# Three graph layers and an edge layer over 64 graphs

A Trainium2 kernel in raw Bass, and a series of changes to it. Each change is traced through the code, then its result is given.

The kernel carries 64 graphs of 128 nodes through three graph layers in 16 groups of four, then through an edge layer graph by graph. In the layer phase trip t works on group t of layer 0, group t - 1 of layer 1 and group t - 2 of layer 2; the edge phase takes 16 chunks of eight neighbours per graph. The sync engine loads and stores, the tensor engine multiplies and transposes into eight PSUM banks, the scalar engine copies banks out and evaluates activations, the vector engine sums and normalises, and gpsimd adds residuals and takes powers. Dependences, also between two instructions of one engine, are ordered by a semaphore increment on the producer, or on a later instruction of its queue, and a counted wait before the consumer; matmuls that accumulate into one bank rely on the tensor engine's program order. SBUF buffers such as `x_all` are fixed allocations that each group or graph updates in place.

## The inputs

The reference program's inputs, by name, type and shape:

~~~text
x: float32 [64, 128, 128]
adj: float32 [64, 128, 128]
L0_gnn_W: float32 [128, 256]
L0_gnn_b: float32 [128]
L1_gnn_W: float32 [128, 128]
L1_gnn_a: float32 [256]
L2_gnn_weight: float32 [128, 128]
L2_gnn_bias: float32 [128]
L3_gnn_W1: float32 [256, 128]
L3_gnn_b1: float32 [128]
L3_gnn_W2: float32 [128, 128]
L3_gnn_b2: float32 [128]
L3_gnn_gamma: float32 [128]
L3_gnn_beta: float32 [128]
~~~

## The kernel

This version passes the check below.

~~~python
from contextlib import ExitStack
import concourse.bass as bass
from concourse import mybir
F32 = mybir.dt.float32
BF16 = mybir.dt.bfloat16
ALU = mybir.AluOpType
ACT = mybir.ActivationFunctionType
AX = mybir.AxisListType
EPS = 1e-5
SLOPE = 0.2
def graph_layers_kernel(nc, x, adj, w0, b0, w1, a1, w2, b2, e_w1, e_b1, e_w2, e_b2, e_gamma, e_beta, out):
    GRAPHS, N, D = x.shape
    P = 128
    assert N == P and D == P
    G = 4
    GROUPS = GRAPHS // G
    GW = G * P
    J = 8
    CHUNKS = P // J
    BANK = 4
    WIDE = 3
    HR = 4
    AHEAD = 2
    ZSLOT = [c % 3 for c in range(CHUNKS - 1)] + [1]
    def previous(slots, c):
        for back in range(1, CHUNKS + 1):
            if slots[(c - back) % CHUNKS] == slots[c]:
                return (0 if c - back >= 0 else 1), (c - back) % CHUNKS
    with ExitStack() as ctx:
        def sb(name, shape, dt=F32):
            return ctx.enter_context(nc.sbuf_tensor(name, shape, dt))
        def sem(name):
            return ctx.enter_context(nc.semaphore(name))
        adj_all = sb("adj_all", [P, GRAPHS, P])
        x_all = sb("x_all", [P, GRAPHS, P])
        aT_all = sb("aT_all", [P, GRAPHS, P])
        bT_all = sb("bT_all", [P, GRAPHS, P])
        ident = sb("ident", [P, P])
        ones16 = sb("ones16", [P, P], BF16)
        w0_sb = sb("w0_sb", [P, 2 * P])
        w0T = sb("w0T", [P, 2, P])
        w1_sb = sb("w1_sb", [P, P])
        a1B = sb("a1B", [P, 2 * P])
        u = sb("u", [P, 2])
        u_dstB = sb("u_dstB", [P, P])
        w2_sb = sb("w2_sb", [P, P])
        b2B = sb("b2B", [P, P])
        e_w1_sb = sb("e_w1_sb", [P, 2, P])
        e_b1_sb = sb("e_b1_sb", [P, 1])
        e_w2_sb = sb("e_w2_sb", [P, P])
        w2c = sb("w2c", [P, P])
        rowB = sb("rowB", [P, 2, P])
        rowT = sb("rowT", [P, 2, P])
        rowH = sb("rowH", [P, 3, 2, P], BF16)
        bias16 = sb("bias16", [P, 2, BANK, P], BF16)
        gammaB = sb("gammaB", [P, P])
        betaB = sb("betaB", [P, P])
        mean_c = sb("mean_c", [P, 2])
        eps_c = sb("eps_c", [P, 1])
        half_c = sb("half_c", [P, G])
        xq = sb("xq", [P, G, P])
        adjq = sb("adjq", [P, G, P])
        xT = sb("xT", [P, G, P])
        proj = sb("proj", [P, G, P])
        y0 = sb("y0", [P, G, P])
        x1T = sb("x1T", [P, G, P])
        h1 = sb("h1", [P, G, P])
        att = sb("att", [P, G, P])
        attT = sb("attT", [P, G, P])
        y1 = sb("y1", [P, G, P])
        x2T = sb("x2T", [P, G, P])
        adjr = sb("adjr", [P, G, P])
        adjT = sb("adjT", [P, G, P])
        supp = sb("supp", [P, G, P])
        y2 = sb("y2", [P, G, P])
        x2b = sb("x2b", [P, G, P])
        x3T = sb("x3T", [P, G, P])
        deg = sb("deg", [P, GRAPHS])
        rdeg = sb("rdeg", [P, G])
        dis = sb("dis", [P, GRAPHS])
        dtmp = sb("dtmp", [P, 3, G])
        src = sb("src", [P, G])
        soft = sb("soft", [P, 5, G])
        lnst = [sb(f"lnst{k}", [P, G, 6]) for k in range(3)]
        lnmv = [sb(f"lnmv{k}", [P, G, 2]) for k in range(3)]
        lnve = [sb(f"lnve{k}", [P, G]) for k in range(3)]
        lnrs = [sb(f"lnrs{k}", [P, G]) for k in range(3)]
        hid = sb("hid", [P, HR, J, P])
        sq = sb("sq", [P, 2, WIDE, P])
        junk = sb("junk", [P, J - WIDE, P])
        ss = sb("ss", [P, 2, J])
        sd = sb("sd", [P, 2, J])
        rs = sb("rs", [P, 2, J])
        wt = sb("wt", [P, 2, J])
        acc = sb("acc", [P, 2, P])
        fin = sb("fin", [P, 3, P])
        carrier = sb("carrier", [P, 2])
        fst = sb("fst", [P, 6])
        fmv = sb("fmv", [P, 2])
        fsd = sb("fsd", [P, 2])
        res = sb("res", [P, P])
        bank = [ctx.enter_context(nc.psum_tensor(f"bank{k}", [P, 512], F32)) for k in range(8)]
        def graphs_of(k):
            return bank[k][:, :].rearrange("p (g n) -> p g n", g=G)
        def per_graph(t):
            return t[:, :].unsqueeze(2).to_broadcast([P, G, P])
        s_w = sem("weights_loaded")
        s_cst = sem("constants_set")
        s_wT = sem("w0_transposed")
        s_set = sem("setup_step")
        s_wready = sem("weights_ready")
        s_xq = sem("x_group_loaded")
        s_aq = sem("adj_group_loaded")
        s_r = sem("adj_again_loaded")
        s_all = sem("kept_inputs_loaded")
        s_xt = sem("xT_in_psum")
        s_xte = sem("xT_ready")
        s_xp = sem("self_and_neighbour_products")
        s_pe = sem("proj_ready")
        s_ag = sem("aggregated_in_psum")
        s_d0 = sem("vector_L0_step")
        s_rs = [sem(f"rsqrt_ready{k}") for k in range(3)]
        s_ve = [sem(f"variance_ready{k}") for k in range(3)]
        s_ds = sem("degree_shifted")
        s_dp = sem("degree_power")
        s_dis = sem("dis_ready")
        s_x1 = sem("x1_ready")
        s_x1k = sem("x1_kept")
        s_x1t = sem("x1T_in_psum")
        s_x1e = sem("x1T_ready")
        s_h = sem("h_and_scores_in_psum")
        s_he = sem("h_ready")
        s_src = sem("src_score_ready")
        s_d1 = sem("vector_L1_step")
        s_nm = sem("scores_ready")
        s_ex = sem("exp_ready")
        s_att = sem("attention_ready")
        s_at = sem("attention_T_in_psum")
        s_ate = sem("attention_T_ready")
        s_mh = sem("attended_in_psum")
        s_rl = sem("attended_relu_ready")
        s_xr = sem("x1_plus_relu_ready")
        s_x2 = sem("x2_ready")
        s_x2k = sem("x2_kept")
        s_x2t = sem("x2T_in_psum")
        s_x2e = sem("x2T_ready")
        s_tr = sem("adjT_in_psum")
        s_tre = sem("adjT_ready")
        s_su = sem("support_in_psum")
        s_sue = sem("support_ready")
        s_xb = sem("x2_plus_bias_ready")
        s_cv = sem("convolved_in_psum")
        s_d2 = sem("vector_L2_step")
        s_x3 = sem("x3_ready")
        s_x3t = sem("x3T_in_psum")
        s_x3e = sem("x3T_ready")
        s_ab = sem("a_and_b_in_psum")
        s_abe = sem("a_and_b_ready")
        s_x3b = sem("residual_ready")
        s_bt = sem("beta_times_degree")
        s_pre = sem("sums_ready")
        s_hid = sem("hidden_ready")
        s_z = sem("z_bank_ready")
        s_sq = sem("squares_ready")
        s_red = sem("squares_summed")
        s_ac = sem("accumulated_squares")
        s_sd = sem("deviation_ready")
        s_wk = sem("weight_step")
        s_acc = sem("z_accumulated")
        s_fin = sem("finish_step")
        s_fsd = sem("finish_deviation")
        s_res = sem("result_ready")
        s_out = sem("result_stored")
        def cols(t, q):
            return t[:, bass.ds(q * G, G), :]
        block = ctx.enter_context(nc.Block())
        @block.sync
        def _(sp):
            def row(ap):
                return ap.rearrange("(a n) -> a n", a=1).to_broadcast([P, ap.shape[0]])
            for dst, s in ((w0_sb[:, :], w0), (w1_sb[:, :], w1), (w2_sb[:, :], w2),
                           (e_w1_sb[:, :, :], e_w1.rearrange("(t h) k -> h t k", t=2)),
                           (e_w2_sb[:, :], e_w2), (e_b1_sb[:, :], e_b1.rearrange("(k a) -> k a", a=1)),
                           (a1B[:, :], row(a1)), (b2B[:, :], row(b2)), (gammaB[:, :], row(e_gamma)),
                           (betaB[:, :], row(e_beta)), (rowB[:, 0, :], row(b0)), (rowB[:, 1, :], row(e_b2))):
                sp.dma_start(dst, s).then_inc(s_w, 16)
            def group(t, q):
                return t[bass.ds(q * G, G), :, :].rearrange("g n d -> n g d")
            def kept(q):
                sp.wait_ge(s_all, q * 32)
                sp.dma_start(cols(x_all, q), group(x, q)).then_inc(s_all, 16)
                sp.dma_start(cols(adj_all, q), group(adj, q)).then_inc(s_all, 16)
            def for_l0(q):
                sp.wait_ge(s_xq, q * 16)
                sp.wait_ge(s_xt, q)
                sp.dma_start(xq[:, :, :], group(x, q)).then_inc(s_xq, 16)
                sp.wait_ge(s_aq, q * 16)
                sp.wait_ge(s_ag, q)
                sp.dma_start(adjq[:, :, :], group(adj, q)).then_inc(s_aq, 16)
            def for_l2(q):
                sp.wait_ge(s_r, q * 16)
                sp.wait_ge(s_tr, q)
                sp.dma_start(adjr[:, :, :], group(adj, q)).then_inc(s_r, 16)
            for_l0(0)
            kept(0)
            with sp.Fori(1, GROUPS) as q:
                kept(q)
                for_l0(q)
                for_l2(q - 1)
            for_l2(GROUPS - 1)
            with sp.Fori(0, GRAPHS) as b:
                sp.wait_ge(s_res, b + 1)
                sp.dma_start(out[bass.ds(b, 1), :, :].rearrange("g n d -> n (g d)"), res[:, :]).then_inc(s_out, 16)
            sp.wait_ge(s_out, 16 * GRAPHS)
        @block.tensor
        def _(pe):
            def transposes(k, source):
                for g in range(G):
                    last = nc.tensor.transpose(bank[k][:, g * P:(g + 1) * P], source[:, g, :], ident[:, :])
                return last
            pe.wait_ge(s_w, 16 * 12)
            pe.wait_ge(s_cst, 1)
            nc.tensor.transpose(bank[0][:, 0:P], w0_sb[:, 0:P], ident[:, :])
            nc.tensor.transpose(bank[0][:, P:2 * P], w0_sb[:, P:2 * P], ident[:, :]).then_inc(s_wT, 1)
            pe.wait_ge(s_wready, 1)
            def l0_transpose(q):
                pe.wait_ge(s_xq, (q + 1) * 16)
                pe.wait_ge(s_x1e, q)
                transposes(0, xq).then_inc(s_xt, 1)
            def l0_project(q):
                pe.wait_ge(s_xte, q + 1)
                pe.wait_ge(s_ve[0], q)
                nc.tensor.matmul(bank[1][:, :], ones16[:, :], bias16[:, 0, :, :], start=True, stop=False,
                                 skip_group_check=True)
                for g in range(G):
                    nc.tensor.matmul(bank[1][:, g * P:(g + 1) * P], xT[:, g, :], w0T[:, 0, :],
                                     start=False, stop=(g == G - 1), skip_group_check=True)
                for g in range(G):
                    last = nc.tensor.matmul(bank[2][:, g * P:(g + 1) * P], xT[:, g, :], w0T[:, 1, :],
                                            start=True, stop=True)
                last.then_inc(s_xp, 1)
            def l0_aggregate(q):
                pe.wait_ge(s_aq, (q + 1) * 16)
                pe.wait_ge(s_pe, q + 1)
                for g in range(G):
                    last = nc.tensor.matmul(bank[2][:, g * P:(g + 1) * P], adjq[:, g, :], proj[:, g, :],
                                            start=True, stop=True)
                last.then_inc(s_ag, 1)
            def l0_x1T(q):
                pe.wait_ge(s_x1, q + 1)
                transposes(0, y0).then_inc(s_x1t, 1)
            def l1_scores(q):
                pe.wait_ge(s_x1e, q + 1)
                pe.wait_ge(s_d1, q)
                for g in range(G):
                    nc.tensor.matmul(bank[3][:, g * P:(g + 1) * P], x1T[:, g, :], w1_sb[:, :], start=True, stop=True)
                pe.wait_ge(s_ate, q)
                nc.tensor.matmul(bank[4][:, :], u_dstB[:, :], x1T[:, :, :], start=True, stop=True)
                pe.wait_ge(s_x2e, q)
                for g in range(G):
                    last = nc.tensor.matmul(bank[5][:, 2 * g:2 * g + 2], x1T[:, g, :], u[:, 0:2],
                                            start=True, stop=True)
                last.then_inc(s_h, 1)
            def l1_transpose(q):
                pe.wait_ge(s_att, q + 1)
                transposes(4, att).then_inc(s_at, 1)
            def l1_attend(q):
                pe.wait_ge(s_ate, q + 1)
                pe.wait_ge(s_he, q + 1)
                for g in range(G):
                    last = nc.tensor.matmul(bank[3][:, g * P:(g + 1) * P], attT[:, g, :], h1[:, g, :],
                                            start=True, stop=True)
                last.then_inc(s_mh, 1)
            def l1_x2T(q):
                pe.wait_ge(s_x2, q + 1)
                transposes(5, y1).then_inc(s_x2t, 1)
            def l2_adjT(q):
                pe.wait_ge(s_r, (q + 1) * 16)
                pe.wait_ge(s_abe, q)
                transposes(6, adjr).then_inc(s_tr, 1)
            def l2_support(q):
                pe.wait_ge(s_x2e, q + 1)
                for g in range(G):
                    last = nc.tensor.matmul(bank[7][:, g * P:(g + 1) * P], x2T[:, g, :], w2_sb[:, :],
                                            start=True, stop=True)
                last.then_inc(s_su, 1)
            def l2_convolve(q):
                pe.wait_ge(s_tre, q + 1)
                pe.wait_ge(s_sue, q + 1)
                for g in range(G):
                    last = nc.tensor.matmul(bank[6][:, g * P:(g + 1) * P], adjT[:, g, :], supp[:, g, :],
                                            start=True, stop=True)
                last.then_inc(s_cv, 1)
            def l2_x3T(q):
                pe.wait_ge(s_x3, q + 1)
                transposes(7, y2).then_inc(s_x3t, 1)
            def l3_inputs(q):
                pe.wait_ge(s_x3e, q + 1)
                nc.tensor.matmul(bank[6][:, :], e_w1_sb[:, 0, :], x3T[:, :, :], start=True, stop=True)
                nc.tensor.matmul(bank[7][:, :], e_w1_sb[:, 1, :], x3T[:, :, :], start=True, stop=True)\
                    .then_inc(s_ab, 1)
            def layers(t, l0, l1, l2):
                if l2: l2_adjT(t - 2)
                if l0: l0_transpose(t)
                if l1: l1_scores(t - 1)
                if l2: l2_support(t - 2)
                if l0: l0_project(t)
                if l2: l2_convolve(t - 2)
                if l1: l1_transpose(t - 1)
                if l0: l0_aggregate(t)
                if l1: l1_attend(t - 1)
                if l2: l2_x3T(t - 2)
                if l2: l3_inputs(t - 2)
                if l0: l0_x1T(t)
                if l1: l1_x2T(t - 1)
            layers(0, True, False, False)
            layers(1, True, True, False)
            with pe.Fori(2, GROUPS) as t:
                layers(t, True, True, True)
            layers(GROUPS, False, True, True)
            layers(GROUPS + 1, False, False, True)
            pe.wait_ge(s_abe, GROUPS)
            pe.wait_ge(s_ve[0], GROUPS)
            pe.wait_ge(s_d1, GROUPS)
            def edge_graph(b, first):
                for c in range(CHUNKS):
                    pe.wait_ge(s_hid, b * CHUNKS + c + 1)
                    back, last_c = previous(ZSLOT, c)
                    for half in range(J // BANK):
                        if not (first and back):
                            pe.wait_ge(s_acc, (b - back) * P + last_c * J + (half + 1) * BANK)
                        z = bank[2 * ZSLOT[c] + half]
                        nc.tensor.matmul(z[:, :], ones16[:, :], bias16[:, 1, :, :], start=True, stop=False,
                                         skip_group_check=True)
                        for m in range(BANK):
                            last = nc.tensor.matmul(z[:, m * P:(m + 1) * P], hid[:, c % HR, half * BANK + m, :],
                                                    w2c[:, :], start=False, stop=(m == BANK - 1),
                                                    skip_group_check=True)
                        last.then_inc(s_z, 1)
            edge_graph(0, True)
            with pe.Fori(1, GRAPHS) as b:
                edge_graph(b, False)
        @block.scalar
        def _(act):
            def copy_bank(dst, k):
                return nc.scalar.activation(dst, graphs_of(k), ACT.Copy)
            act.wait_ge(s_wT, 1)
            nc.scalar.activation(w0T[:, :, :], bank[0][:, 0:2 * P].rearrange("p (t n) -> p t n", t=2), ACT.Copy)\
                .then_inc(s_set, 1)
            def l0_xT(q):
                act.wait_ge(s_xt, q + 1)
                act.wait_ge(s_xp, q)
                copy_bank(xT[:, :, :], 0).then_inc(s_xte, 1)
            def l0_proj(q):
                act.wait_ge(s_xp, q + 1)
                act.wait_ge(s_ag, q)
                copy_bank(proj[:, :, :], 2).then_inc(s_pe, 1)
            def l0_x1T(q):
                act.wait_ge(s_x1t, q + 1)
                act.wait_ge(s_h, q)
                copy_bank(x1T[:, :, :], 0).then_inc(s_x1e, 1)
            def l1_h(q):
                act.wait_ge(s_h, q + 1)
                act.wait_ge(s_att, q)
                nc.scalar.activation(src[:, :], bank[5][:, 0:2 * G].rearrange("p (g t) -> p g t", t=2)[:, :, 0],
                                     ACT.Copy).then_inc(s_src, 1)
                act.wait_ge(s_mh, q)
                copy_bank(h1[:, :, :], 3).then_inc(s_he, 1)
            def l1_exp(q):
                act.wait_ge(s_nm, q + 1)
                for g in range(G):
                    last = nc.scalar.activation(att[:, g, :], att[:, g, :], ACT.Exp, bias=soft[:, 1, g:g + 1],
                                                accum_out=soft[:, 2, g:g + 1])
                last.then_inc(s_ex, 1)
            def l1_attT(q):
                act.wait_ge(s_at, q + 1)
                act.wait_ge(s_mh, q)
                copy_bank(attT[:, :, :], 4).then_inc(s_ate, 1)
            def l1_relu(q):
                act.wait_ge(s_mh, q + 1)
                act.wait_ge(s_x2t, q)
                nc.scalar.activation(y1[:, :, :], graphs_of(3), ACT.Relu, scale=1.0 - SLOPE).then_inc(s_rl, 1)
            def l1_x2T(q):
                act.wait_ge(s_x2t, q + 1)
                act.wait_ge(s_su, q)
                copy_bank(x2T[:, :, :], 5).then_inc(s_x2e, 1)
            def l2_adjT(q):
                act.wait_ge(s_tr, q + 1)
                act.wait_ge(s_cv, q)
                copy_bank(adjT[:, :, :], 6).then_inc(s_tre, 1)
            def l2_support(q):
                act.wait_ge(s_su, q + 1)
                act.wait_ge(s_dis, q + 1)
                act.wait_ge(s_d2, 2 * q)
                for g in range(G):
                    last = nc.scalar.activation(supp[:, g, :], bank[7][:, g * P:(g + 1) * P], ACT.Copy,
                                                scale=dis[:, bass.ds(q * G + g, 1)])
                last.then_inc(s_sue, 1)
            def l2_x3T(q):
                act.wait_ge(s_x3t, q + 1)
                act.wait_ge(s_ab, q)
                copy_bank(x3T[:, :, :], 7).then_inc(s_x3e, 1)
            def l3_inputs(q):
                act.wait_ge(s_ab, q + 1)
                nc.scalar.activation(cols(aT_all, q), graphs_of(6), ACT.Identity, bias=e_b1_sb[:, 0:1])
                copy_bank(cols(bT_all, q), 7).then_inc(s_abe, 1)
            def layers(t, l0, l1, l2):
                if l2: l2_adjT(t - 2)
                if l0: l0_xT(t)
                if l1: l1_h(t - 1)
                if l2: l2_support(t - 2)
                if l0: l0_proj(t)
                if l1: l1_exp(t - 1)
                if l1: l1_attT(t - 1)
                if l1: l1_relu(t - 1)
                if l2: l2_x3T(t - 2)
                if l2: l3_inputs(t - 2)
                if l0: l0_x1T(t)
                if l1: l1_x2T(t - 1)
            layers(0, True, False, False)
            layers(1, True, True, False)
            with act.Fori(2, GROUPS) as t:
                layers(t, True, True, True)
            layers(GROUPS, False, True, True)
            layers(GROUPS + 1, False, False, True)
            def relu(g, c):
                act.wait_ge(s_pre, g + 1)
                nc.scalar.activation(hid[:, c % HR, :, :], hid[:, c % HR, :, :], ACT.Relu).then_inc(s_hid, 1)
            def squares(g, c):
                slot = c % 2
                act.wait_ge(s_z, 2 * g + 1)
                z = bank[2 * ZSLOT[c]][:, :].rearrange("p (m l) -> p m l", m=BANK)
                nc.scalar.activation(sq[:, slot, :, :], z[:, 0:WIDE, :], ACT.Square).then_inc(s_sq, 1)
                for m in range(WIDE, J):
                    if m == BANK:
                        act.wait_ge(s_z, 2 * g + 2)
                    z = bank[2 * ZSLOT[c] + m // BANK][:, (m % BANK) * P:(m % BANK + 1) * P]
                    last = nc.scalar.activation(junk[:, m - WIDE, :], z, ACT.Square, accum_out=ss[:, slot, m:m + 1])
                last.then_inc(s_ac, 1)
            def deviation(g, c):
                slot = c % 2
                act.wait_ge(s_red, g + 1)
                act.wait_ge(s_ac, g + 1)
                nc.scalar.activation(sd[:, slot, :], ss[:, slot, :], ACT.Sqrt, bias=eps_c[:, 0:1], scale=1.0 / P)\
                    .then_inc(s_sd, 1)
            def finish_deviation(b):
                act.wait_ge(s_fin, 5 * b + 5)
                nc.scalar.activation(fsd[:, 0:1], fmv[:, 1:2], ACT.Sqrt, bias=eps_c[:, 0:1]).then_inc(s_fsd, 1)
            def edge_graph(b, first, last):
                for c in range(CHUNKS):
                    g = b * CHUNKS + c
                    squares(g, c)
                    if not (last and c + AHEAD >= CHUNKS):
                        relu(g + AHEAD, c + AHEAD)
                    deviation(g, c)
                    if c == 7 and not first:
                        finish_deviation(b - 1)
            for c in range(AHEAD):
                relu(c, c)
            edge_graph(0, True, False)
            with act.Fori(1, GRAPHS - 1) as b:
                edge_graph(b, False, False)
            edge_graph(GRAPHS - 1, False, True)
            finish_deviation(GRAPHS - 1)
        @block.gpsimd
        def _(pool):
            nc.gpsimd.memset(ident[:, :], 0.0).then_inc(s_set, 1)
            nc.gpsimd.memset(half_c[:, :], -0.5).then_inc(s_set, 1)
            nc.gpsimd.memset(eps_c[:, :], EPS).then_inc(s_set, 1)
            nc.gpsimd.memset(ones16[:, :], 1.0).then_inc(s_set, 1)
            nc.gpsimd.memset(bias16[:, :, :, :], 0.0).then_inc(s_set, 1)
            pool.wait_ge(s_set, 5)
            nc.gpsimd.affine_select(out=ident[:, :], in_=ident[:, :], compare_op=ALU.not_equal, fill=1.0,
                                    base=0, pattern=[[-1, P]], channel_multiplier=1).then_inc(s_cst, 1)
            def rsqrt(k, q):
                pool.wait_ge(s_ve[k], q + 1)
                nc.gpsimd.tensor_tensor(lnrs[k][:, :], lnve[k][:, :], half_c[:, :], ALU.pow).then_inc(s_rs[k], 1)
            def degree(q):
                pool.wait_ge(s_ds, q + 1)
                nc.gpsimd.tensor_tensor(dtmp[:, 2, :], dtmp[:, 1, :], half_c[:, :], ALU.pow).then_inc(s_dp, 1)
            def l1_residual(q):
                pool.wait_ge(s_rl, q + 1)
                pool.wait_ge(s_x1k, q + 1)
                nc.gpsimd.tensor_tensor(y1[:, :, :], y1[:, :, :], cols(x_all, q), ALU.add).then_inc(s_xr, 1)
            def l2_bias(q):
                pool.wait_ge(s_x2k, q + 1)
                pool.wait_ge(s_d2, 2 * q)
                nc.gpsimd.tensor_tensor(x2b[:, :, :], cols(x_all, q),
                                        b2B[:, :].unsqueeze(1).to_broadcast([P, G, P]), ALU.add).then_inc(s_xb, 1)
            pool.wait_ge(s_wready, 1)
            def layers(t, l0, l1, l2):
                if l2: l2_bias(t - 2)
                if l0: degree(t)
                if l1: l1_residual(t - 1)
                if l2: rsqrt(2, t - 2)
                if l0: rsqrt(0, t)
                if l1: rsqrt(1, t - 1)
            layers(0, True, False, False)
            layers(1, True, True, False)
            with pool.Fori(2, GROUPS) as t:
                layers(t, True, True, True)
            layers(GROUPS, False, True, True)
            layers(GROUPS + 1, False, False, True)
            def sums(b, c, first):
                if not (first and c < HR):
                    pool.wait_ge(s_z, 2 * (b * CHUNKS + c - HR + 1))
                nc.gpsimd.tensor_tensor(hid[:, c % HR, :, :],
                                        aT_all[:, bass.ds(b, 1), :].to_broadcast([P, J, P]),
                                        bT_all[:, bass.ds(b, 1), c * J:(c + 1) * J].rearrange("p g j -> p (g j)")
                                        .unsqueeze(2).to_broadcast([P, J, P]), ALU.add).then_inc(s_pre, 1)
            pool.wait_ge(s_abe, GROUPS)
            for c in range(CHUNKS):
                sums(0, c, True)
            with pool.Fori(1, GRAPHS) as b:
                for c in range(CHUNKS):
                    sums(b, c, False)
        @block.vector
        def _(dve):
            steps = [0]
            s_v = sem("vector_setup")
            def step(ins):
                steps[0] += 1
                ins.then_inc(s_v, 1)
                dve.wait_ge(s_v, steps[0])
            dve.wait_ge(s_w, 16 * 12)
            dve.wait_ge(s_cst, 1)
            step(nc.vector.memset(carrier[:, :], 0.0))
            for t in range(2):
                step(nc.vector.tensor_tensor_reduce(junk[:, 0, :], w1_sb[:, :], a1B[:, t * P:(t + 1) * P], 1.0, 0.0,
                                                    ALU.mult, ALU.add, u[:, t:t + 1]))
            step(nc.vector.tensor_copy(u_dstB[:, :], u[:, 1:2].to_broadcast([P, P])))
            step(nc.vector.tensor_reduce(mean_c[:, 0:1], e_w2_sb[:, :], AX.X, ALU.add))
            step(nc.vector.tensor_reduce(mean_c[:, 1:2], rowB[:, 1, :], AX.X, ALU.add))
            step(nc.vector.tensor_scalar(mean_c[:, :], mean_c[:, :], 1.0 / P, None, ALU.mult))
            step(nc.vector.tensor_scalar(w2c[:, :], e_w2_sb[:, :], mean_c[:, 0:1], None, ALU.subtract))
            step(nc.vector.tensor_scalar(rowB[:, 1, :], rowB[:, 1, :], mean_c[:, 1:2], None, ALU.subtract))
            rest = rowB
            for k in range(3):
                step(nc.vector.tensor_copy(rowH[:, k, :, :], rest[:, :, :]))
                step(nc.vector.tensor_tensor(rowT[:, :, :], rest[:, :, :], rowH[:, k, :, :], ALU.subtract))
                rest = rowT
                row = slice(32 * k, 32 * k + 1)
                for t in range(2):
                    step(nc.vector.tensor_copy(bias16[row, t, :, :],
                                               rowH[row, k, t, :].unsqueeze(1).to_broadcast([1, BANK, P])))
            dve.wait_ge(s_set, 6)
            step(nc.vector.tensor_copy(mean_c[:, :], u[:, :]))
            nc.vector.tensor_copy(mean_c[:, :], u[:, :]).then_inc(s_wready, 1)
            def norm_stats(k, y, q):
                for g in range(G):
                    last = nc.vector.bn_stats(lnst[k][:, g, :], y[:, g, :])
                last.then_inc(s_ln[k], 1)
                wait_apart(s_ln[k], 2 * q + 1)
                for g in range(G):
                    last = nc.vector.bn_aggr(lnmv[k][:, g, :], lnst[k][:, g, :])
                last.then_inc(s_ln[k], 1)
                dve.wait_ge(s_ln[k], 2 * q + 2)
                nc.vector.tensor_scalar(lnve[k][:, :], lnmv[k][:, :, 1], EPS, None, ALU.add).then_inc(s_ve[k], 1)
            def wait_apart(s, count):
                dve.wait_ge(s, count)
                nc.vector.tensor_copy(carrier[:, 1:2], carrier[:, 0:1])
            s_ln = [sem(f"norm_step{k}") for k in range(3)]
            def normalise(k, y, q, done):
                dve.wait_ge(s_rs[k], q + 1)
                for g in range(G):
                    last = nc.vector.tensor_scalar(y[:, g, :], y[:, g, :], lnmv[k][:, g, 0:1], lnrs[k][:, g:g + 1],
                                                   ALU.subtract, ALU.mult)
                last.then_inc(done, 1)
            def l0_degree(q):
                dve.wait_ge(s_all, (q + 1) * 32)
                d = deg[:, bass.ds(q * G, G)]
                nc.vector.tensor_reduce(d, cols(adj_all, q), AX.X, ALU.add).then_inc(s_dg, 1)
                dve.wait_ge(s_dg, 3 * q + 1)
                nc.vector.tensor_scalar(dtmp[:, 0, :], d, 1.0, 0.0, ALU.add, ALU.is_equal).then_inc(s_dg, 1)
                nc.vector.reciprocal(rdeg[:, :], d)
                dve.wait_ge(s_dg, 3 * q + 2)
                nc.vector.scalar_tensor_tensor(out=dtmp[:, 1, :], in0=d, scalar=1.0, in1=dtmp[:, 0, :],
                                               op0=ALU.add, op1=ALU.add).then_inc(s_ds, 1)
                nc.vector.tensor_scalar(dtmp[:, 0, :], dtmp[:, 0, :], -1.0, 1.0, ALU.mult, ALU.add)\
                    .then_inc(s_dg, 1)
            s_dg = sem("degree_step")
            def l0_dis(q):
                dve.wait_ge(s_dp, q + 1)
                dve.wait_ge(s_dg, 3 * q + 3)
                nc.vector.tensor_tensor(dis[:, bass.ds(q * G, G)], dtmp[:, 2, :], dtmp[:, 0, :], ALU.mult)\
                    .then_inc(s_dis, 1)
            def l0_sum(q):
                dve.wait_ge(s_ag, q + 1)
                dve.wait_ge(s_x1t, q)
                nc.vector.tensor_tensor(y0[:, :, :], graphs_of(2), per_graph(rdeg), ALU.mult).then_inc(s_d0, 1)
                dve.wait_ge(s_d0, 3 * q + 1)
                nc.vector.tensor_tensor(y0[:, :, :], graphs_of(1), y0[:, :, :], ALU.add).then_inc(s_d0, 1)
                dve.wait_ge(s_d0, 3 * q + 2)
                nc.vector.scalar_tensor_tensor(out=y0[:, :, :], in0=y0[:, :, :], scalar=0.0, in1=cols(x_all, q),
                                               op0=ALU.max, op1=ALU.add).then_inc(s_d0, 1)
                dve.wait_ge(s_d0, 3 * q + 3)
                norm_stats(0, y0, q)
            def l0_norm(q):
                normalise(0, y0, q, s_x1)
                wait_apart(s_x1, q + 1)
                nc.vector.tensor_copy(cols(x_all, q), y0[:, :, :]).then_inc(s_x1k, 1)
            def l1_scores(q):
                dve.wait_ge(s_h, q + 1)
                dve.wait_ge(s_src, q + 1)
                dve.wait_ge(s_at, q)
                nc.vector.tensor_reduce(soft[:, 0, :], graphs_of(4), AX.X, ALU.max).then_inc(s_sf, 1)
                nc.vector.tensor_tensor(att[:, :, :], graphs_of(4), per_graph(src), ALU.add).then_inc(s_sf, 1)
                dve.wait_ge(s_sf, 4 * q + 1)
                nc.vector.scalar_tensor_tensor(out=soft[:, 3, :], in0=src[:, :], scalar=-1.0, in1=soft[:, 0, :],
                                               op0=ALU.mult, op1=ALU.subtract).then_inc(s_sf, 1)
                dve.wait_ge(s_sf, 4 * q + 3)
                nc.vector.scalar_tensor_tensor(out=soft[:, 1, :], in0=soft[:, 3, :], scalar=SLOPE, in1=soft[:, 3, :],
                                               op0=ALU.mult, op1=ALU.min).then_inc(s_sf, 1)
                dve.wait_ge(s_sf, 4 * q + 4)
                nc.vector.scalar_tensor_tensor(out=att[:, :, :], in0=att[:, :, :], scalar=SLOPE, in1=att[:, :, :],
                                               op0=ALU.mult, op1=ALU.max).then_inc(s_nm, 1)
            s_sf = sem("softmax_step")
            s_rd = sem("denominator_inverted")
            def l1_attention(q):
                dve.wait_ge(s_ex, q + 1)
                nc.vector.reciprocal(soft[:, 4, :], soft[:, 2, :]).then_inc(s_rd, 1)
                dve.wait_ge(s_rd, q + 1)
                for g in range(G):
                    last = nc.vector.scalar_tensor_tensor(
                        out=att[:, g, :], in0=att[:, g, :], scalar=soft[:, 4, g:g + 1],
                        in1=adj_all[:, bass.ds(q * G + g, 1), :].rearrange("p g n -> p (g n)"),
                        op0=ALU.mult, op1=ALU.add)
                last.then_inc(s_att, 1)
            def l1_sum(q):
                dve.wait_ge(s_xr, q + 1)
                nc.vector.scalar_tensor_tensor(out=y1[:, :, :], in0=graphs_of(3), scalar=SLOPE, in1=y1[:, :, :],
                                               op0=ALU.mult, op1=ALU.add).then_inc(s_d1, 1)
                dve.wait_ge(s_d1, q + 1)
                norm_stats(1, y1, q)
            def l1_norm(q):
                normalise(1, y1, q, s_x2)
                wait_apart(s_x2, q + 1)
                nc.vector.tensor_copy(cols(x_all, q), y1[:, :, :]).then_inc(s_x2k, 1)
            def l2_sum(q):
                dve.wait_ge(s_cv, q + 1)
                dve.wait_ge(s_x3t, q)
                dve.wait_ge(s_x3b, q)
                nc.vector.tensor_tensor(y2[:, :, :], graphs_of(6), supp[:, :, :], ALU.add).then_inc(s_d2, 1)
                dve.wait_ge(s_d2, 2 * q + 1)
                dve.wait_ge(s_xb, q + 1)
                for g in range(G):
                    last = nc.vector.scalar_tensor_tensor(out=y2[:, g, :], in0=y2[:, g, :],
                                                          scalar=dis[:, bass.ds(q * G + g, 1)], in1=x2b[:, g, :],
                                                          op0=ALU.mult, op1=ALU.add)
                last.then_inc(s_d2, 1)
                dve.wait_ge(s_d2, 2 * q + 2)
                norm_stats(2, y2, q)
            def l2_norm(q):
                normalise(2, y2, q, s_x3)
                dve.wait_ge(s_x3, q + 1)
                for g in range(G):
                    last = nc.vector.scalar_tensor_tensor(
                        out=x_all[:, bass.ds(q * G + g, 1), :].rearrange("p g n -> p (g n)"), in0=betaB[:, :],
                        scalar=deg[:, bass.ds(q * G + g, 1)], in1=y2[:, g, :], op0=ALU.mult, op1=ALU.add)
                last.then_inc(s_x3b, 1)
            def layers(t, l0, l1, l2):
                if l0: l0_degree(t)
                if l1: l1_scores(t - 1)
                if l0: l0_dis(t)
                if l1: l1_attention(t - 1)
                if l2: l2_sum(t - 2)
                if l0: l0_sum(t)
                if l2: l2_norm(t - 2)
                if l1: l1_sum(t - 1)
                if l0: l0_norm(t)
                if l1: l1_norm(t - 1)
            layers(0, True, False, False)
            layers(1, True, True, False)
            with dve.Fori(2, GROUPS) as t:
                layers(t, True, True, True)
            layers(GROUPS, False, True, True)
            layers(GROUPS + 1, False, False, True)
            def reduce(g, c):
                slot = c % 2
                dve.wait_ge(s_sq, g + 1)
                nc.vector.tensor_reduce(ss[:, slot, 0:WIDE], sq[:, slot, :, :], AX.X, ALU.add).then_inc(s_red, 1)
            def finish(b, k):
                if k == 0:
                    dve.wait_ge(s_acc, (b + 1) * P)
                    nc.vector.tensor_tensor(fin[:, 0, :], acc[:, 0, :], acc[:, 1, :], ALU.add).then_inc(s_fin, 1)
                if k == 1:
                    dve.wait_ge(s_fin, 5 * b + 1)
                    nc.vector.tensor_tensor(fin[:, 1, :], fin[:, 0, :], gammaB[:, :], ALU.mult).then_inc(s_fin, 1)
                if k == 2:
                    dve.wait_ge(s_fin, 5 * b + 2)
                    nc.vector.tensor_tensor(fin[:, 2, :], fin[:, 1, :],
                                            x_all[:, bass.ds(b, 1), :].rearrange("p g n -> p (g n)"), ALU.add)\
                        .then_inc(s_fin, 1)
                if k == 3:
                    dve.wait_ge(s_fin, 5 * b + 3)
                    nc.vector.bn_stats(fst[:, :], fin[:, 2, :]).then_inc(s_fin, 1)
                if k == 4:
                    wait_apart(s_fin, 5 * b + 4)
                    nc.vector.bn_aggr(fmv[:, :], fst[:, :]).then_inc(s_fin, 1)
                if k == 5:
                    dve.wait_ge(s_fsd, b + 1)
                    nc.vector.reciprocal(fsd[:, 1:2], fsd[:, 0:1]).then_inc(s_frd, 1)
                if k == 6:
                    dve.wait_ge(s_frd, b + 1)
                    dve.wait_ge(s_out, 16 * b)
                    nc.vector.tensor_scalar(res[:, :], fin[:, 2, :], fmv[:, 0:1], fsd[:, 1:2],
                                            ALU.subtract, ALU.mult).then_inc(s_res, 1)
            s_frd = sem("finish_inverted")
            FINISH = {0: 0, 1: 1, 2: 2, 3: 3, 4: 4, 9: 5, 10: 6}
            def edge_graph(b, first, last):
                for c in range(CHUNKS):
                    g = b * CHUNKS + c
                    slot = c % 2
                    dve.wait_ge(s_sd, g + 1)
                    nc.vector.reciprocal(rs[:, slot, :], sd[:, slot, :]).then_inc(s_wk, 1)
                    if c in FINISH and not first:
                        finish(b - 1, FINISH[c])
                    if not (last and c == CHUNKS - 1):
                        reduce(g + 1, c + 1)
                    dve.wait_ge(s_wk, 2 * g + 1)
                    nc.vector.tensor_tensor(wt[:, slot, :], rs[:, slot, :],
                                            adj_all[:, bass.ds(b, 1), c * J:(c + 1) * J].rearrange("p g j -> p (g j)"),
                                            ALU.mult).then_inc(s_wk, 1)
                    dve.wait_ge(s_wk, 2 * g + 2)
                    for m in range(J):
                        z = bank[2 * ZSLOT[c] + m // BANK][:, (m % BANK) * P:(m % BANK + 1) * P]
                        a = acc[:, m % 2, :]
                        if c == 0 and m < 2:
                            nc.vector.tensor_scalar(a, z, wt[:, slot, m:m + 1], None, ALU.mult).then_inc(s_acc, 1)
                        else:
                            dve.wait_ge(s_acc, b * P + c * J + m - 1)
                            nc.vector.scalar_tensor_tensor(out=a, in0=z, scalar=wt[:, slot, m:m + 1], in1=a,
                                                           op0=ALU.mult, op1=ALU.add).then_inc(s_acc, 1)
            reduce(0, 0)
            edge_graph(0, True, False)
            with dve.Fori(1, GRAPHS - 1) as b:
                edge_graph(b, False, False)
            edge_graph(GRAPHS - 1, False, True)
            for k in range(7):
                finish(GRAPHS - 1, k)
_INS = ['x', 'adj', 'L0_gnn_W', 'L0_gnn_b', 'L1_gnn_W', 'L1_gnn_a', 'L2_gnn_weight', 'L2_gnn_bias', 'L3_gnn_W1',
        'L3_gnn_b1', 'L3_gnn_W2', 'L3_gnn_b2', 'L3_gnn_gamma', 'L3_gnn_beta']
_OUTS = [((64, 128, 128), 'float32')]
def kernel(**inputs):
    import numpy as _np
    import concourse.bacc as _bacc
    from concourse import mybir as _mybir
    from concourse.bass_utils import run_bass_kernel_spmd as _run
    nc = _bacc.Bacc("TRN2", target_bir_lowering=False, num_devices=1)
    arrays, args = {}, []
    for name in _INS:
        a = _np.ascontiguousarray(inputs[name])
        arrays[f"in_{name}_dram"] = a
        args.append(nc.dram_tensor(f"in_{name}_dram", a.shape, _mybir.dt.from_np(a.dtype), kind="ExternalInput").ap())
    for i, (shape, dtype) in enumerate(_OUTS):
        dt = _mybir.dt.from_np(_np.dtype(dtype))
        args.append(nc.dram_tensor(f"out_{i}_dram", shape, dt, kind="ExternalOutput").ap())
    graph_layers_kernel(nc, *args)
    r = _run(nc, [arrays], core_ids=[0])
    return r.results[0]["out_0_dram"]
~~~

## The check

Each version is built for the chip and then run in the instruction-level simulator with its race detector on. The run must end, and the outputs must be finite and agree with the reference within bounds. A version can fail by a data race (a PSUM bank conflict among them), a semaphore race, a deadlock, NaN or inf, wrong values, a read of memory that it has not written, or a refusal by the build. The simulator fills memory that was never written with NaN and refuses most reads of bytes that still belong to an earlier tile.

## Change 1, to the kernel above

~~~diff
--- before.py
+++ after.py
@@ -87,14 +87,13 @@
         lnrs = [sb(f"lnrs{k}", [P, G]) for k in range(3)]
         hid = sb("hid", [P, HR, J, P])
         sq = sb("sq", [P, 2, WIDE, P])
-        junk = sb("junk", [P, J - WIDE, P])
+        junk = sb("junk", [P, P])
         ss = sb("ss", [P, 2, J])
         sd = sb("sd", [P, 2, J])
         rs = sb("rs", [P, 2, J])
         wt = sb("wt", [P, 2, J])
         acc = sb("acc", [P, 2, P])
         fin = sb("fin", [P, 3, P])
-        carrier = sb("carrier", [P, 2])
         fst = sb("fst", [P, 6])
         fmv = sb("fmv", [P, 2])
         fsd = sb("fsd", [P, 2])
@@ -435,7 +434,7 @@
                     if m == BANK:
                         act.wait_ge(s_z, 2 * g + 2)
                     z = bank[2 * ZSLOT[c] + m // BANK][:, (m % BANK) * P:(m % BANK + 1) * P]
-                    last = nc.scalar.activation(junk[:, m - WIDE, :], z, ACT.Square, accum_out=ss[:, slot, m:m + 1])
+                    last = nc.scalar.activation(junk[:, :], z, ACT.Square, accum_out=ss[:, slot, m:m + 1])
                 last.then_inc(s_ac, 1)
             def deviation(g, c):
                 slot = c % 2
@@ -524,9 +523,8 @@
                 dve.wait_ge(s_v, steps[0])
             dve.wait_ge(s_w, 16 * 12)
             dve.wait_ge(s_cst, 1)
-            step(nc.vector.memset(carrier[:, :], 0.0))
             for t in range(2):
-                step(nc.vector.tensor_tensor_reduce(junk[:, 0, :], w1_sb[:, :], a1B[:, t * P:(t + 1) * P], 1.0, 0.0,
+                step(nc.vector.tensor_tensor_reduce(junk[:, :], w1_sb[:, :], a1B[:, t * P:(t + 1) * P], 1.0, 0.0,
                                                     ALU.mult, ALU.add, u[:, t:t + 1]))
             step(nc.vector.tensor_copy(u_dstB[:, :], u[:, 1:2].to_broadcast([P, P])))
             step(nc.vector.tensor_reduce(mean_c[:, 0:1], e_w2_sb[:, :], AX.X, ALU.add))
@@ -550,15 +548,15 @@
                 for g in range(G):
                     last = nc.vector.bn_stats(lnst[k][:, g, :], y[:, g, :])
                 last.then_inc(s_ln[k], 1)
-                wait_apart(s_ln[k], 2 * q + 1)
+                set_up()
+                dve.wait_ge(s_ln[k], 2 * q + 1)
                 for g in range(G):
                     last = nc.vector.bn_aggr(lnmv[k][:, g, :], lnst[k][:, g, :])
                 last.then_inc(s_ln[k], 1)
                 dve.wait_ge(s_ln[k], 2 * q + 2)
                 nc.vector.tensor_scalar(lnve[k][:, :], lnmv[k][:, :, 1], EPS, None, ALU.add).then_inc(s_ve[k], 1)
-            def wait_apart(s, count):
-                dve.wait_ge(s, count)
-                nc.vector.tensor_copy(carrier[:, 1:2], carrier[:, 0:1])
+            def set_up():
+                dve.wait_ge(s_cst, 1)
             s_ln = [sem(f"norm_step{k}") for k in range(3)]
             def normalise(k, y, q, done):
                 dve.wait_ge(s_rs[k], q + 1)
@@ -566,13 +564,16 @@
                     last = nc.vector.tensor_scalar(y[:, g, :], y[:, g, :], lnmv[k][:, g, 0:1], lnrs[k][:, g:g + 1],
                                                    ALU.subtract, ALU.mult)
                 last.then_inc(done, 1)
+                set_up()
+                dve.wait_ge(done, q + 1)
             def l0_degree(q):
                 dve.wait_ge(s_all, (q + 1) * 32)
                 d = deg[:, bass.ds(q * G, G)]
                 nc.vector.tensor_reduce(d, cols(adj_all, q), AX.X, ALU.add).then_inc(s_dg, 1)
+                set_up()
                 dve.wait_ge(s_dg, 3 * q + 1)
+                nc.vector.reciprocal(rdeg[:, :], d)
                 nc.vector.tensor_scalar(dtmp[:, 0, :], d, 1.0, 0.0, ALU.add, ALU.is_equal).then_inc(s_dg, 1)
-                nc.vector.reciprocal(rdeg[:, :], d)
                 dve.wait_ge(s_dg, 3 * q + 2)
                 nc.vector.scalar_tensor_tensor(out=dtmp[:, 1, :], in0=d, scalar=1.0, in1=dtmp[:, 0, :],
                                                op0=ALU.add, op1=ALU.add).then_inc(s_ds, 1)
@@ -597,7 +598,6 @@
                 norm_stats(0, y0, q)
             def l0_norm(q):
                 normalise(0, y0, q, s_x1)
-                wait_apart(s_x1, q + 1)
                 nc.vector.tensor_copy(cols(x_all, q), y0[:, :, :]).then_inc(s_x1k, 1)
             def l1_scores(q):
                 dve.wait_ge(s_h, q + 1)
@@ -634,7 +634,6 @@
                 norm_stats(1, y1, q)
             def l1_norm(q):
                 normalise(1, y1, q, s_x2)
-                wait_apart(s_x2, q + 1)
                 nc.vector.tensor_copy(cols(x_all, q), y1[:, :, :]).then_inc(s_x2k, 1)
             def l2_sum(q):
                 dve.wait_ge(s_cv, q + 1)
@@ -652,7 +651,6 @@
                 norm_stats(2, y2, q)
             def l2_norm(q):
                 normalise(2, y2, q, s_x3)
-                dve.wait_ge(s_x3, q + 1)
                 for g in range(G):
                     last = nc.vector.scalar_tensor_tensor(
                         out=x_all[:, bass.ds(q * G + g, 1), :].rearrange("p g n -> p (g n)"), in0=betaB[:, :],
@@ -695,7 +693,8 @@
                     dve.wait_ge(s_fin, 5 * b + 3)
                     nc.vector.bn_stats(fst[:, :], fin[:, 2, :]).then_inc(s_fin, 1)
                 if k == 4:
-                    wait_apart(s_fin, 5 * b + 4)
+                    set_up()
+                    dve.wait_ge(s_fin, 5 * b + 4)
                     nc.vector.bn_aggr(fmv[:, :], fst[:, :]).then_inc(s_fin, 1)
                 if k == 5:
                     dve.wait_ge(s_fsd, b + 1)
~~~

The change drops `carrier` and `wait_apart` in favour of `set_up()` plus a plain wait, moves the wait on `done` into `normalise`, reorders two instructions in `l0_degree`, and narrows `junk` to one row block. Two things are to be checked: whether consecutive Square activations in `squares` may write the same bytes of `junk`, and whether each `bn_aggr` reads `lnst` or `fst` only after `bn_stats` has written it.

With `WIDE = 3` and `J = 8`, the loop `for m in range(WIDE, J)` issues five Square activations per chunk. The changed line gives all five the output `junk[:, :]`; of their outputs, only the `accum_out` columns of `ss` differ. Between m = 3 and m = 4 stands `act.wait_ge(s_z, 2 * g + 2)`, a count that the tensor engine posts. For the first chunk that post follows `s_hid` at 1, so it covers the scalar engine only through its first Relu, which precedes the Square of m = 3. `s_ac` is posted only by m = 7. No line orders the m = 4 write of `junk` behind the m = 3 write.

Each `bn_aggr` on `lnst` stands behind `dve.wait_ge(s_ln[k], 2 * q + 1)`, posted by the fourth `bn_stats`. The one on `fst` waits for `5 * b + 4`, posted by the `bn_stats` of `k == 3`. Both reads are ordered.

The two writes of `junk` are a data race under the check's rule. Nothing reads `junk`, so values on a chip would not be harmed.

Verdict: it fails with a data race.

Result: the version failed with a data race.

~~~text
RaceCondition: Single-core race (core 0)
WRITE(junk) without proper synchronization with prior op WRITE(junk) which is Activation instruction #325, but this WRITE is only synchronized with Activation instructions through #322.
Prior Instruction I-1122 : ACT Activation out=[dt.float32@junk_set:[[128, 128], [1, 128]], dt.float32@ss_set+3:[[16, 128], [1, 1]]] in=[dt.float32@bank0_set+384:[[512, 128], [1, 128]], 0, 1, 0] func=ActivationFunctionType.Square 
Current Instruction I-1124 : ACT Activation wait:S[z_bank_ready]>=2 out=[dt.float32@junk_set:[[128, 128], [1, 128]], dt.float32@ss_set+4:[[16, 128], [1, 1]]] in=[dt.float32@bank1_set:[[512, 128], [1, 128]], 0, 1, 0] func=ActivationFunctionType.Square 
~~~

## Change 2, to the kernel above

~~~diff
--- before.py
+++ after.py
@@ -570,9 +570,9 @@
                 dve.wait_ge(s_all, (q + 1) * 32)
                 d = deg[:, bass.ds(q * G, G)]
                 nc.vector.tensor_reduce(d, cols(adj_all, q), AX.X, ALU.add).then_inc(s_dg, 1)
-                dve.wait_ge(s_dg, 3 * q + 1)
+                wait_apart(s_dg, 3 * q + 1)
+                nc.vector.reciprocal(rdeg[:, :], d)
                 nc.vector.tensor_scalar(dtmp[:, 0, :], d, 1.0, 0.0, ALU.add, ALU.is_equal).then_inc(s_dg, 1)
-                nc.vector.reciprocal(rdeg[:, :], d)
                 dve.wait_ge(s_dg, 3 * q + 2)
                 nc.vector.scalar_tensor_tensor(out=dtmp[:, 1, :], in0=d, scalar=1.0, in1=dtmp[:, 0, :],
                                                op0=ALU.add, op1=ALU.add).then_inc(s_ds, 1)
~~~

The change replaces the first `s_dg` wait in `l0_degree` with `wait_apart` and issues the reciprocal into `rdeg` ahead of the `tensor_scalar` into `dtmp`. Two things are to be checked: whether the added write of `carrier[:, 1:2]` is ordered against the other writes of it, and whether `rdeg` is complete before `l0_sum` reads it and is not overwritten before that read.

`l0_degree(q)` posts `s_dg` three times, and the reduction posts `3 * q + 1`, the count that `wait_apart` now waits for. Its copy then writes `carrier[:, 1:2]`. The older copy is in `l0_norm(0)` before group 1 and in `l1_norm` before later groups; before group 0 there is only the memset, which `step` waits for. The reduction is issued after the older copy, and the Trainium skill's page "PSUM — Partial Sum Buffer" states that the VectorE queue is strict FIFO, so the count covers that copy. The next copy, in `norm_stats`, waits for `2 * q + 1` on `s_ln[k]`, posted by a `bn_stats` issued after the new copy. All writes are ordered.

The reciprocal reads `d` behind the same wait. The `tensor_scalar` after it posts `3 * q + 2`, and the wait for that count covers `rdeg` before `l0_sum(q)` reads it. That read posts `3 * q + 1` on `s_d0`, which `l0_sum` waits for, and the next write of `rdeg` comes a trip later. The swapped instructions share only the input `d`.

Verdict: it passes the check.

Result: the version passed the check.

## Change 3, to the kernel above

~~~diff
--- before.py
+++ after.py
@@ -203,14 +203,18 @@
                 sp.dma_start(adjr[:, :, :], group(adj, q)).then_inc(s_r, 16)
             for_l0(0)
             kept(0)
-            with sp.Fori(1, GROUPS) as q:
+            kept(1)
+            for_l0(1)
+            for_l2(0)
+            with sp.Fori(2, GROUPS) as q:
                 kept(q)
                 for_l0(q)
                 for_l2(q - 1)
             for_l2(GROUPS - 1)
             with sp.Fori(0, GRAPHS) as b:
                 sp.wait_ge(s_res, b + 1)
-                sp.dma_start(out[bass.ds(b, 1), :, :].rearrange("g n d -> n (g d)"), res[:, :]).then_inc(s_out, 16)
+                sp.dma_start(out[bass.ds(b, 1), :, :].rearrange("g n d -> n g d"),
+                             x_all[:, bass.ds(b, 1), :]).then_inc(s_out, 16)
             sp.wait_ge(s_out, 16 * GRAPHS)
         @block.tensor
         def _(pe):
~~~

The change writes the first iteration of the sync engine's load loop out before the loop, and makes the store to `out` read `x_all` instead of `res`. Two things are to be checked: whether the peeled calls keep the order and wait counts of `s_all`, `s_xq`, `s_aq` and `s_r`, and whether `x_all[:, b, :]` holds the final result for graph `b` once `s_res` reaches `b + 1`.

`GROUPS` is 64 / 4 = 16, and the loop body is `kept(q)`, `for_l0(q)`, `for_l2(q - 1)`. The lines written out call these three in that order for q = 1. Their waits are 32 on `s_all`, 16 on `s_xq` and `s_aq`, 1 on `s_xt` and `s_ag`, and 0 on `s_r` and `s_tr`. The loop resumes at q = 2 with 64 on `s_all`. Order and counts are unchanged.

`s_res` is posted in `finish` at `k == 6`, by the `tensor_scalar` that writes `res` from `fin[:, 2, :]`, `fmv` and `fsd`. The last write of `x_all[:, b, :]` is in `l2_norm`: `betaB` times `deg` plus `y2`. After that, `k == 2` only reads it, as an addend to the scaled edge sum in `fin`.

The store is ordered and its shapes agree, since the `x_all` writes precede `s_res` on the vector engine and none follow. What it sends is the layer 2 result plus beta times the degree, without the accumulated edge sum and without the closing normalisation. All 64 graphs of `out` receive wrong values.

Verdict: it gives wrong values.

Result: the version gave wrong values.

~~~text
output 0 (64, 128, 128): relative error 1.899e+00 (under 2e-2 is asked for); farthest at (11, 99, 63): 10.628145217895508 for 1.3135747909545898
~~~

## Change 4, to the kernel above

~~~diff
--- before.py
+++ after.py
@@ -557,8 +557,9 @@
                 dve.wait_ge(s_ln[k], 2 * q + 2)
                 nc.vector.tensor_scalar(lnve[k][:, :], lnmv[k][:, :, 1], EPS, None, ALU.add).then_inc(s_ve[k], 1)
             def wait_apart(s, count):
+                count = count if isinstance(count, int) else dve.snap(count)
+                dve.wait_ge(s_cst, 1)
                 dve.wait_ge(s, count)
-                nc.vector.tensor_copy(carrier[:, 1:2], carrier[:, 0:1])
             s_ln = [sem(f"norm_step{k}") for k in range(3)]
             def normalise(k, y, q, done):
                 dve.wait_ge(s_rs[k], q + 1)
~~~

The change rewrites `wait_apart` to snap a non-integer count, wait on `s_cst` and then on the given semaphore, with no copy into `carrier`. Two things are to be checked: whether `dve.snap(count)` yields the current iteration's value at every call inside `dve.Fori`, and whether the instruction after `wait_apart` starts only once the writes counted by that semaphore have landed.

Inside `dve.Fori` the count is an expression of the loop register, such as `2 * q + 1` with q = t - 1 or `5 * b + 4`. `dve.snap(count)` stands in the loop body at each call and turns the register into a value there, so every trip takes its own. In the trips written out, `layers(0)`, `layers(1)`, `layers(16)`, `layers(17)`, and in `finish` for the last two graphs, the count is a Python integer and is used directly.

`s_cst` was posted once by `affine_select` and already awaited in the setup, so that wait holds nothing back. The next one orders the reader. `bn_stats` posts `2 * q + 1` on `s_ln[k]`; the fourth `tensor_scalar` of `normalise` posts `q + 1` on `done`; the `bn_stats` of `k == 3` is the fourth of five posts on `s_fin` per graph, hence `5 * b + 4`. Each post sits on the last producing instruction of a strict FIFO queue and covers those before it. The following `bn_aggr` or `tensor_copy` reads complete data. `carrier` keeps only its memset and has no reader, so losing the copy loses no ordering.

Verdict: it passes the check.

Result: the version passed the check.

## Change 5, on top of change 2

~~~diff
--- before.py
+++ after.py
@@ -597,7 +597,6 @@
                 norm_stats(0, y0, q)
             def l0_norm(q):
                 normalise(0, y0, q, s_x1)
-                wait_apart(s_x1, q + 1)
                 nc.vector.tensor_copy(cols(x_all, q), y0[:, :, :]).then_inc(s_x1k, 1)
             def l1_scores(q):
                 dve.wait_ge(s_h, q + 1)
~~~

The change removes the `wait_apart(s_x1, q + 1)` call that stands in `l0_norm` between `normalise` and the copy of `y0` into `x_all`. Two things are to be checked: whether that `tensor_copy` reads `y0` only after the writes of `normalise` have landed, and whether the remaining copies into `carrier[:, 1:2]` are still ordered against each other.

`normalise(0, y0, q, s_x1)` begins with `dve.wait_ge(s_rs[k], q + 1)`. Gpsimd posts that count after `s_ve[0]`, which the vector engine posted with its `tensor_scalar` into `lnve`, so the wait covers the vector engine up to there. Four `tensor_scalar` instructions follow, each writing one 128-column block of `y0`, and the fourth posts `s_x1`. The next instruction is now `nc.vector.tensor_copy(cols(x_all, q), y0[:, :, :])`, which reads all four blocks. No vector-engine line waits for `s_x1` any more.

The Trainium skill's page "VectorE: DVE Perf Modes" states that the drain after an instruction does not make a same-engine read-after-write safe. The copy is thus unordered against even the first block's write, and on a chip it could take stale columns into `x_all`. This is met at q = 0, in the first trip.

The other copies into `carrier[:, 1:2]` stay ordered. Each waits for a count posted by a reduction, a `bn_stats` or a `tensor_scalar` issued after the preceding copy. The data race is the read of `y0`.

Verdict: it fails with a data race.

Result: the version failed with a data race.

~~~text
RaceCondition: Single-core race (core 0)
READ(y0) without proper synchronization with prior op WRITE(y0) which is DVE instruction #46, but this READ is only synchronized with DVE instructions through #45.
Prior Instruction I-2291 : DVE TensorScalarPtr wait:S[rsqrt_ready0]>=1 out=[dt.float32@y0_set:[[512, 128], [1, 128]]] in=[dt.float32@y0_set:[[512, 128], [1, 128]], dt.float32@lnmv0_set:[[8, 128], [1, 1]], dt.float32@lnrs0_set:[[4, 128], [1, 1]]] op0=AluOpType.subtract reverse0=False op1=AluOpType.mult reverse1=False apply_transpose=False is_tensor_scalar_addr=False is_scalar_tensor_tensor=False is_tensor_tensor_scan=False negate_second_output=False 
Current Instruction I-2295 : DVE TensorCopy out=[dt.float32@x_all_set:[[8192, 128], [1, 512]]] in=[dt.float32@y0_set:[[512, 128], [1, 512]]]  update:S[x1_kept]++1
~~~
